# A change to a kernel

A Trainium2 kernel in Tile. Each change is traced through the code before it is run; then its result is given, and at the end why.

## The inputs

From the reference program:

~~~python
kernel_name = 'mk_prb_d2_jaxref_r4_4eaf77'
~~~

The reference program's inputs, by name, type and shape:

~~~text
L0_attn_x: float32 [8, 512, 256]
L0_attn_W_qkv: float32 [256, 768]
L0_attn_b_qkv: float32 [768]
L0_ffn_centroids: float32 [8, 256]
L0_ffn_ln_g: float32 [8, 256]
L0_ffn_ln_b: float32 [8, 256]
L0_ffn_w1: float32 [8, 1024, 256]
L0_ffn_b1: float32 [8, 1024]
L0_ffn_w2: float32 [8, 256, 1024]
L0_ffn_b2: float32 [8, 256]
L1_attn_Wqkv_w: float32 [768, 256]
L1_attn_Wqkv_b: float32 [768]
L1_attn_conv_w: float32 [256, 256, 3]
L1_attn_conv_b: float32 [256]
L1_attn_out_w: float32 [256, 256]
L1_attn_out_b: float32 [256]
L1_ffn_U1: float32 [256, 64]
L1_ffn_V1: float32 [64, 1024]
L1_ffn_b1: float32 [1024]
L1_ffn_U2: float32 [1024, 64]
L1_ffn_V2: float32 [64, 256]
L1_ffn_b2: float32 [256]
~~~

## The kernel

This version passes the check below. Parts that the changes do not touch are left out, as marked.

~~~python
from contextlib import ExitStack
import concourse.bass as bass
import concourse.tile as tile
from concourse import mybir
from concourse.bass import IndirectOffsetOnAxis
from concourse.masks import make_identity, make_upper_triangular
from concourse._compat import with_exitstack
F32 = mybir.dt.float32
BF16 = mybir.dt.bfloat16
I32 = mybir.dt.int32
AF = mybir.ActivationFunctionType
ALU = mybir.AluOpType
AX = mybir.AxisListType
ET = mybir.EngineType
PSUM = bass.MemoryType.PSUM
DRAM = bass.MemoryType.DRAM
P = 128
NB = 8
S = 512
D = 256
NC = S // P
NT = NB * NC
HG = 4
HD = 16
PH = 32
NE = 8
FF = 1024
NFC = FF // P
EPS = 1e-5
NEG = -1e30
TB = 256
NBLK = NB * S // TB + NE - 1
RANK = 64
STEPS = (8, 6)
LEAD = (12, 12)
EARLY = 4
MOE_PER_STEP = 2.08
LAG = 7
O_W1 = 0
O_W2 = O_W1 + 2 * FF
O_G = O_W2 + NFC * D
O_B = O_G + 2
O_B1 = O_B + 2
O_B2 = O_B1 + NFC
ROW = O_B2 + D
FIRST = (
# ... lines 47 to 49 left out
SECOND = (
# ... lines 51 to 53 left out
THIRD = (
# ... lines 55 to 57 left out
SC_SEQ = (
# ... lines 59 to 62 left out
MX_SEQ = (
# ... lines 64 to 66 left out
AV_AT = (
# ... lines 68 to 70 left out
    def __init__(self, t):
        self.t = t
class Work:
    def __init__(self):
        self.due = []
        self.n = 0
        self.stream = iter(())
        self.gate = 0
        self.room = 0.0
    def add(self, earliest, deadline, cost, fn):
        self.due.append((deadline, self.n, earliest, cost, fn))
        self.n += 1
        self.due.sort(key=lambda d: d[:2])
    def first(self):
        while self.due and self.due[0][0] < 0:
            self.due.pop(0)[4]()
    def fill(self, t, per_step, most):
        self.room = min(self.room + per_step, 2 * per_step)
        n = 0
        while True:
            ready = [d for d in self.due if d[2] <= t]
            forced = ready and ready[0][0] <= t
            if not forced and (n == most or self.room <= 0):
                return
            if ready and ready[0][0] <= t + 4:
                d = ready[0]
            else:
                cost = next(self.stream, None) if self.gate <= t else None
                if isinstance(cost, At):
                    self.gate = cost.t
                    continue
                if cost is not None:
                    self.room -= cost
                    continue
                if not ready:
                    return
                d = ready[0]
# ... lines 108 to 111 left out
    def drain(self):
        while self.due:
            self.due.pop(0)[4]()
        for _ in self.stream:
            pass
@with_exitstack
def block_kernel(ctx: ExitStack, tc: tile.TileContext, x, a0_wqk, a0_bqk, a0_wv, a0_bv, cent, experts,
# ... lines 119 to 121 left out
    xr = x.rearrange("b (c p) d -> b p c d", p=P)
    outr = out.rearrange("b (c p) d -> b p c d", p=P)
    const = ctx.enter_context(tc.tile_pool(name="const", bufs=1))
    big = ctx.enter_context(tc.tile_pool(name="big", bufs=NB))
    work = ctx.enter_context(tc.tile_pool(name="work", bufs=2))
    small = ctx.enter_context(tc.tile_pool(name="small", bufs=4))
    psum = ctx.enter_context(tc.tile_pool(name="psum", bufs=1, space=PSUM))
    dram = ctx.enter_context(tc.tile_pool(name="dram", bufs=1, space=DRAM))
    acc = []
    for b in range(NB):
        a = big.tile([P, NC, D], F32, tag="acc", name=f"acc{b}")
        nc.sync.dma_start(out=a, in_=xr[b])
        acc.append(a)
    ident = const.tile([P, P], F32, name="ident")
    make_identity(nc, ident)
    ident_bf = const.tile([P, P], BF16, name="ident_bf")
    nc.vector.tensor_copy(ident_bf, ident)
    mask_t = const.tile([P, 2 * P], BF16, name="mask_t")
    nc.gpsimd.memset(mask_t, 0.0)
    for i in range(2):
        half = mask_t[:, i * P : (i + 1) * P]
        nc.gpsimd.affine_select(
            out=half, in_=half, pattern=[[1, P]], compare_op=ALU.is_ge, fill=NEG, base=0, channel_multiplier=-1
        )
    vbuf = []
    def value_buffer(pool):
        v = pool.tile([P, NC, 16, PH], F32, name=f"v{len(vbuf)}", bufs=1)
        nc.gpsimd.memset(v, 0.0)
        nc.gpsimd.memset(v[:, :, :, HD : HD + 1], 1.0)
        vbuf.append(v)
    for _ in range(2):
        value_buffer(const)
    banks = [psum.tile([P, S], F32, name=f"bank{i}") for i in range(8)]
    rings = {}
    def share_banks(**kinds):
        rings.update({k: list(v) for k, v in kinds.items()})
    def bank(kind="mm"):
        rings[kind].append(rings[kind].pop(0))
        return rings[kind][-1]
    def banks_first():
        share_banks(mx=banks[:4], mm=banks[4:])
    def banks_alone():
        share_banks(mx=banks[:3], sc=banks[3:6], av=banks[6:7], mm=banks[7:])
    def banks_last():
        share_banks(sc=banks[:5], av=banks[6:7], mm=banks[5:6] + banks[7:])
    def banks_experts():
        share_banks(mx=banks[:2], sc=banks[4:6], av=banks[6:7], mm=banks[2:4] + banks[7:])
    class Norms:
        def __init__(self, pool, bs, nm, twice):
            self.bs, self.nm, self.twice = bs, nm, twice
            n = len(bs) * NC
            self.mv = pool.tile([P, n, 2], F32, name=f"mv{nm}", bufs=1)
            self.rs = pool.tile([P, 2 if twice else 1, n], F32, name=f"rs{nm}", bufs=1)
            self.rs1 = pool.tile([P, n], F32, name=f"rs1{nm}", bufs=1) if twice else None
            self.nm2 = pool.tile([P, n], F32, name=f"nn{nm}", bufs=1) if twice else None
            self.nm_t = pool.tile([P, n], F32, name=f"nm{nm}", bufs=1)
        def stats(self, i, chunks=range(NC)):
            src = acc[self.bs[i]]
            st = small.tile([P, NC, 6], F32, tag="st", name=f"st{self.nm}_{i}_{chunks[0]}")
            for c in chunks:
                nc.vector.bn_stats(st[:, c, :], src[:, c, :])
                nc.vector.bn_aggr(self.mv[:, i * NC + c, :], st[:, c, :])
        def close(self):
            rs = self.rs
            nc.vector.tensor_scalar(rs[:, 0, :], self.mv[:, :, 1], EPS, None, ALU.add)
            if self.twice:
                nc.vector.tensor_scalar(rs[:, 1, :], self.mv[:, :, 1], 1.0 + EPS, EPS * EPS, ALU.mult, ALU.add)
            nc.scalar.activation(rs, rs, AF.Sqrt)
            nc.vector.reciprocal(rs, rs)
            if self.twice:
                nc.vector.scalar_tensor_tensor(self.nm2, self.mv[:, :, 0], -1.0, rs[:, 1, :], ALU.mult, ALU.mult)
                nc.vector.tensor_scalar(self.rs1, rs[:, 0, :], 1.0, None, ALU.add)
            nc.vector.scalar_tensor_tensor(self.nm_t, self.mv[:, :, 0], -1.0, rs[:, 0, :], ALU.mult, ALU.mult)
        def norm(self, i, dst, chunks=range(NC)):
            for c in chunks:
                n = i * NC + c
                nc.scalar.activation(
                    dst[:, c, :], acc[self.bs[i]][:, c, :], AF.Identity, bias=self.nm_t[:, n : n + 1],
                    scale=self.rs[:, 0, n : n + 1],
                )
    def to_features(src, dst, off, k, nm, eng=None):
        ps = bank()
        for c in range(NC):
            nc.tensor.transpose(ps[:, c * P : (c + 1) * P], src[:, c, k * P : (k + 1) * P], ident)
        if k == 0 and eng is None:
            nc.vector.tensor_copy(dst[:, k, off : off + S], ps)
        else:
            nc.scalar.copy(dst[:, k, off : off + S], ps)
    row_i = const.tile([P, 2], I32, name="row_i")
    nc.gpsimd.iota(row_i[:, 0:1], pattern=[[0, 1]], base=0, channel_multiplier=1)
    nc.vector.tensor_scalar(row_i[:, 1:2], row_i[:, 0:1], HD, None, ALU.bitwise_and)
    rows = const.tile([P, 2], F32, name="rows")
    nc.vector.tensor_scalar(rows[:, 0:1], row_i[:, 1:2], 0, None, ALU.is_equal)
    nc.vector.tensor_scalar(rows[:, 1:2], row_i[:, 1:2], 0, None, ALU.is_gt)
    def take(ps, half, bias, dst, eng):
        if eng == "v":
            nc.vector.tensor_scalar(dst, ps, rows[:, half : half + 1], bias[:, half : half + 1], ALU.mult, ALU.add)
        else:
            nc.scalar.activation(
                dst, ps, AF.Identity, bias=bias[:, half : half + 1], scale=rows[:, half : half + 1]
            )
    def project(w, col, src, nm):
        ps = bank()
        for k in range(2):
            nc.tensor.matmul(
                ps, lhsT=w[:, k, col : col + P], rhs=src[:, k, :], start=(k == 0), stop=(k == 1)
            )
        return ps
    def values(w, bias, src, dst, h, nm):
        ps = bank()
        for j in range(2):
            c = 2 * h + j
            for k in range(2):
                nc.tensor.matmul(
                    ps[:, j * D : (j + 1) * D],
                    lhsT=src[:, k, c * P : (c + 1) * P],
                    rhs=w[:, k, :],
                    start=(k == 0),
                    stop=(k == 1),
                )
        for j in range(2):
            nc.vector.tensor_tensor(
                dst[:, 2 * h + j, :, 0:HD],
                ps[:, j * D : (j + 1) * D].rearrange("p (h d) -> p h d", d=HD),
                bias.rearrange("p (h d) -> p h d", d=HD),
                ALU.add,
            )
    class Job:
        def __init__(self, nm, causal, scale, v, g, done, pool):
            self.nm, self.causal, self.scale, self.v, self.g, self.done = nm, causal, scale, v, g, done
            self.pool = pool
            self.q = self.k = None
            self.m = None
            self.seq = int(causal)
            self.shift_row = (HD, 0)[g % 2]
            self.e = {}
            self.av = None
        def scores(self, i):
            blocks, pr = MX_SEQ[self.causal][i]
            if i == 0:
                self.m = small.tile([P, NC, 4, 1], F32, tag="m", name=f"m{self.nm}")
            heads = [bank("mx") for _ in range(2)]
            parts, at = [], 0
            for qc in blocks:
                nk = (qc + 1) * P if self.causal else S
                parts.append((qc, at, nk))
                at += nk
            mm = [
                [
                    lambda h=h, qc=qc, at=at, nk=nk: nc.tensor.matmul(
                        heads[h % 2][:, at : at + nk],
                        lhsT=self.q[h * PH : (h + 1) * PH, qc * P : (qc + 1) * P],
                        rhs=self.k[h * PH : (h + 1) * PH, :nk],
                        start=True,
                        stop=True,
                    )
                    for h in (2 * pr, 2 * pr + 1)
                ]
                for qc, at, nk in reversed(parts)
            ]
            def after():
                for h in (2 * pr, 2 * pr + 1):
                    for qc, at, nk in parts:
                        src = heads[h % 2][:, at : at + nk]
                        if not self.causal:
                            nc.vector.tensor_reduce(self.m[:, qc, h, :], src, AX.X, ALU.max, negate=True)
                            continue
                        junk = l1.tile([P, S], BF16, tag="junk", name=f"jk{self.nm}_{qc}_{h}", bufs=1)
                        nc.vector.tensor_tensor_reduce(
                            out=junk[:, :nk], in0=src, in1=cmask[:, S - nk :], scale=1.0, scalar=-3e38,
                            op0=ALU.add, op1=ALU.max, accum_out=self.m[:, qc, h, :],
                        )
            return mm, after
        def shift(self):
            ps = bank()
            nc.tensor.transpose(ps[0 : 4 * NC, 0:P], self.m.rearrange("p c h o -> p (c h o)"), ident)
            mT = small.tile([4 * NC, P], F32, tag="mT", name=f"mT{self.nm}")
            if self.causal:
                nc.vector.tensor_scalar(mT, ps[0 : 4 * NC, 0:P], -1.0, None, ALU.mult)
            else:
                nc.vector.tensor_copy(mT, ps[0 : 4 * NC, 0:P])
            for c in range(NC):
                nc.sync.dma_start(out=self.q[self.shift_row : P : PH, c * P : (c + 1) * P], in_=mT[4 * c : 4 * c + 4, :])
        def exps(self, i):
            blocks, pr = SC_SEQ[self.seq][i]
            heads = [bank("sc") for _ in range(2)]
            parts, at = [], 0
            for kc in blocks:
                lo = kc * P if self.causal else 0
                parts.append((kc, at, lo))
                at += S - lo
            mm = [
                [
                    lambda h=h, kc=kc, at=at, lo=lo: nc.tensor.matmul(
                        heads[h % 2][:, at : at + S - lo],
                        lhsT=self.k[h * PH : (h + 1) * PH, kc * P : (kc + 1) * P],
                        rhs=self.q[h * PH : (h + 1) * PH, lo:],
                        start=kc == blocks[-1],
                        stop=not self.causal,
                    )
                    for h in (2 * pr, 2 * pr + 1)
                ]
                for kc, at, lo in reversed(parts)
            ]
            n = at
            def after():
                if self.causal:
                    for h in range(2):
                        nc.tensor.matmul(
                            heads[h][:, : len(blocks) * P], lhsT=ident_bf, rhs=mask_t[:, : len(blocks) * P],
                            start=False, stop=True,
                        )
                e = self.pool.tile(
                    [P, 2, n], F32, tag=f"e{blocks[0]}" if self.causal else "e", name=f"e{self.nm}_{i}",
                    bufs=3 if self.causal else 4,
                )
                for h in range(2):
                    nc.scalar.activation(e[:, h, :], heads[h][:, :n], AF.Exp, scale=self.scale)
                for kc, at, lo in parts:
                    self.e[kc, pr] = e[:, :, at : at + S - lo]
            return mm, after
        def attend(self, kc, first, last):
            if first:
                self.av = bank("av")
            lo = kc * P if self.causal else 0
            es = [self.e.pop((kc, pr)) for pr in range(2)]
            for h in range(4):
                nc.tensor.matmul(
                    self.av[h * PH : (h + 1) * PH, lo:],
                    lhsT=self.v[:, kc, 4 * self.g + h, :],
                    rhs=es[h // 2][:, h % 2, :],
                    start=first,
                    stop=last,
                )
    def run(jobs, work_of, layer, per_step, most):
        steps, lead = STEPS[layer], LEAD[layer]
        end = steps * len(jobs)
        if layer == 1:
            for job in jobs[-(lead // steps) :]:
                job.seq = 2
        attends = {}
        for j, job in enumerate(jobs):
            av_at = AV_AT[job.seq]
            for i, blocks in av_at.items():
                attends.setdefault(lead + steps * j + i, []).append((job, blocks, i == max(av_at)))
        def attend(t):
            for job, blocks, last in attends.pop(t, ()):
                for kc in blocks:
                    job.attend(kc, kc == 0, last and kc == blocks[-1])
                if last:
                    job.done(job, t)
        work_of.first()
        for t in range(max(attends) + 1):
            work_of.t = t
# ... lines 376 to 378 left out
            if t >= lead or layer == 1:
                maxima = (t,)
            else:
                maxima = (t, t + 1) if t % 2 == 0 else ()
            scores = (t - lead,) if t < end else (t - lead, t - lead + 1) if (t - end) % 2 == 0 else ()
            if t == end:
                banks_last()
            for at, call in [(i, Job.scores) for i in maxima] + [(i, Job.exps) for i in scores]:
                j, i = divmod(at, steps)
                if 0 <= j < len(jobs):
                    m, a = call(jobs[j], i)
                    mm.append(m)
# ... lines 391 to 395 left out
            for f in after:
                f()
            work_of.fill(t, per_step, most)
            attend(t)
        work_of.drain()
    fgs, yns, norms_of = {}, {}, {}
    def second(pieces):
        for p in pieces.split():
# ... lines 404 to 407 left out
            if do == "s":
                first = b < EARLY
                bs = range(EARLY) if first else range(EARLY, NB)
                if bs[0] not in norms_of:
                    norms_of[bs[0]] = Norms(mid, bs, "dc"[first], False)
            n = norms_of.get(0 if b < EARLY else EARLY)
            if do == "g":
                fgs[b] = mid.tile([P, NC, D], F32, tag="fg", name=f"fg{b}", bufs=2)
                for c in range(NC):
                    t = b * NC + c
                    nc.gpsimd.indirect_dma_start(
                        out=fgs[b][:, c, :],
                        out_offset=None,
                        in_=fs_d[:, :],
                        in_offset=IndirectOffsetOnAxis(ap=pos_i[:, t : t + 1], axis=0),
                    )
            elif do in "+P":
                for c in range(2) if do == "+" else range(2, NC):
                    t = b * NC + c
                    a = acc[b][:, c, :]
                    nc.vector.scalar_tensor_tensor(
                        a, fgs[b][:, c, :], alpha[:, t : t + 1], a, ALU.mult, ALU.add
                    )
            elif do in "sS":
                n.stats(n.bs.index(b), range(2) if do == "s" else range(2, NC))
            elif do in "nN":
                if do == "n":
                    yns[b] = work.tile([P, NC, D], F32, tag="o", name=f"yn{b}")
                n.norm(n.bs.index(b), yns[b], range(2) if do == "n" else range(2, NC))
            else:
                t = big.tile([P, 2, S], F32, tag="xT", name=f"yT{b}")
# ... lines 439 to 442 left out
    pos_i = const.tile([P, NT], I32, name="pos_i")
    alpha = const.tile([P, NT], F32, name="alpha")
    wrow_i = const.tile([P, NBLK], I32, name="wrow_i")
    hs_d = dram.tile([NBLK * TB, D], F32, name="hs_d")
    fs_d = dram.tile([NBLK * TB, D], F32, name="fs_d")
    xT1 = []
    mids = ExitStack()
    mid = mids.enter_context(tc.tile_pool(name="mid", bufs=1, side="right"))
    u1_sb = mid.tile([P, 2, 2, RANK], F32, name="u1_sb")
    v1_sb = mid.tile([P, FF], F32, name="v1_sb")
    v2_sb = mid.tile([P, D], F32, name="v2_sb")
    fb1_sb = mid.tile([P, NFC], F32, name="fb1_sb")
    u2_sb = mid.tile([P, NFC, RANK], F32, name="u2_sb")
    ob_sb = const.tile([P, D], F32, name="ob_sb")
    def load_ffn():
        for i in range(2):
            r = slice(i * RANK, (i + 1) * RANK)
            nc.sync.dma_start(out=u1_sb[:, :, i, :], in_=u1)
            nc.sync.dma_start(out=v1_sb[r, :], in_=v1)
            nc.sync.dma_start(out=v2_sb[r, :], in_=v2)
        nc.sync.dma_start(out=fb1_sb, in_=f_b1)
        nc.sync.dma_start(out=u2_sb, in_=u2)
    with ExitStack() as l0:
        w0 = l0.enter_context(tc.tile_pool(name="w0", bufs=1))
        q0 = l0.enter_context(tc.tile_pool(name="q0", bufs=4))
        wqk0 = w0.tile([P, 2, 2 * D], F32, name="wqk0")
        nc.scalar.dma_start(out=wqk0, in_=a0_wqk)
        bqk0 = w0.tile([P, 4, 2], F32, name="bqk0")
        nc.scalar.dma_start(out=bqk0, in_=a0_bqk)
        wv0 = w0.tile([P, 2, D], F32, name="wv0")
        nc.scalar.dma_start(out=wv0, in_=a0_wv)
        bv0 = w0.tile([P, D], F32, name="bv0")
        nc.scalar.dma_start(out=bv0, in_=a0_bv)
        cent_sb = w0.tile([P, 2, PH], F32, name="cent_sb")
# ... lines 477 to 479 left out
        pre = later.enter_context(tc.tile_pool(name="pre", bufs=1))
        aff = pre.tile([P, NT, NE], F32, name="aff")
        zeros = pre.tile([P, 2 * D], F32, name="zeros")
        nc.gpsimd.memset(zeros, 0.0)
        hs_z = hs_d.rearrange("(n p r) d -> n p (r d)", p=P, r=2)
        h0 = []
        firsts0 = {}
        def first_norm(norms, i):
            b = norms.bs[i]
            xn = work.tile([P, NC, D], F32, tag="o", name=f"xn{b}")
            norms.norm(i, xn)
            h = pre.tile([P, NC, D], F32, tag="h0", name=f"h0_{b}", bufs=NB)
            for c in range(NC):
                n = i * NC + c
                nc.gpsimd.tensor_scalar(
                    h[:, c, :], acc[b][:, c, :], norms.rs[:, 1, n : n + 1], norms.nm2[:, n : n + 1],
                    ALU.mult, ALU.add,
                )
                firsts0[b, c] = norms, n
            h0.append(h)
            return xn
        def first_sum(b, c):
            norms, n = firsts0[b, c]
            a = acc[b][:, c, :]
            nc.gpsimd.tensor_scalar(a, a, norms.rs1[:, n : n + 1], norms.nm_t[:, n : n + 1], ALU.mult, ALU.add)
        def first_features(b, xn):
            t = big.tile([P, 2, S], F32, tag="xT", name=f"xT{b}")
            for k in range(2):
                to_features(xn, t, 0, k, f"a{b}", "s")
            xT.append(t)
        def affinities(b):
            ps = bank()
            for k in range(2):
                for c in range(NC):
                    nc.tensor.matmul(
                        ps[c * PH : (c + 1) * PH, 0:P],
                        lhsT=cent_sb[:, k, :],
# ... lines 517 to 520 left out
            affT = pre.tile([P, P], F32, tag="affT", name=f"affT{b}", bufs=2)
            nc.scalar.copy(affT, ps[:, 0:P])
            ps = bank()
            nc.tensor.transpose(ps[:, 0:P], affT, ident)
            nc.vector.tensor_copy(
                aff[:, b * NC : (b + 1) * NC, :], ps[:, 0:P].rearrange("p (c e) -> p c e", e=PH)[:, :, :NE]
            )
        def pt(shape, name, tag=None, bufs=1):
            return pre.tile(shape, F32, name=name, tag=tag or name, bufs=bufs)
# ... lines 530 to 554 left out
        def routing():
# ... lines 556 to 618 left out
            nc.vector.tensor_scalar(wrow, wrow, float(NE - 1), float(P), ALU.min, ALU.mult)
            nc.vector.tensor_scalar(wrow, wrow, iota_p, None, ALU.add)
            nc.vector.tensor_copy(wrow_i, wrow)
            for t in range(NT):
                nc.gpsimd.indirect_dma_start(
                    out=hs_d[:, :],
                    out_offset=IndirectOffsetOnAxis(ap=pos_i[:, t : t + 1], axis=0),
                    in_=h0[t // NC][:, t % NC, :],
                    in_offset=None,
                )
                first_sum(t // NC, t % NC)
                yield At(todo.t + 1)
        class Block:
            def __init__(self, moe, n):
                self.moe, self.n = moe, n
                self.w = moe.tile([P, ROW], F32, tag="w", name=f"w{n}")
                nc.gpsimd.indirect_dma_start(
                    out=self.w[:, :],
                    out_offset=None,
                    in_=experts,
                    in_offset=IndirectOffsetOnAxis(ap=wrow_i[:, n : n + 1], axis=0),
                )
                self.hs = moe.tile([P, TB // P, D], F32, tag="hs", name=f"hs{n}", bufs=1)
# ... lines 642 to 644 left out
            def features(self):
                n, w = self.n, self.w
                ps = bank()
                for k in range(2):
                    for j in range(TB // P):
                        nc.tensor.transpose(
                            ps[:, k * TB + j * P : k * TB + (j + 1) * P], self.hs[:, j, k * P : (k + 1) * P], ident
                        )
                self.hsT = self.moe.tile([P, 2, TB], F32, tag="hsT", name=f"hsT{n}", bufs=1)
                for k in range(2):
                    nc.vector.tensor_scalar(
# ... lines 656 to 658 left out
                        w[:, O_B + k : O_B + k + 1],
                        ALU.mult,
                        ALU.add,
                    )
            def hidden(self, f2):
                n, w = self.n, self.w
                if f2 == 0:
                    self.hT = self.moe.tile([P, NFC, TB], F32, tag="hT", name=f"hT{n}", bufs=1)
                ps = bank()
                for i in range(2):
                    fc = 2 * f2 + i
                    for k in range(2):
                        nc.tensor.matmul(
                            ps[:, i * TB : (i + 1) * TB],
                            lhsT=w[:, O_W1 + k * FF + fc * P : O_W1 + k * FF + (fc + 1) * P],
# ... lines 674 to 677 left out
                for i in range(2):
                    fc = 2 * f2 + i
                    b1c = w[:, O_B1 + fc : O_B1 + fc + 1]
                    if i == 0:
                        nc.scalar.activation(self.hT[:, fc, :], ps[:, i * TB : (i + 1) * TB], AF.Relu, bias=b1c)
                    else:
                        nc.vector.tensor_scalar(
                            self.hT[:, fc, :], ps[:, i * TB : (i + 1) * TB], b1c, 0.0, ALU.add, ALU.max
                        )
            def output(self, j):
                n, w = self.n, self.w
                ps = bank()
                for fc in range(NFC):
                    nc.tensor.matmul(
                        ps[:, 0:D],
                        lhsT=self.hT[:, fc, j * P : (j + 1) * P],
# ... lines 694 to 697 left out
                if j == 0:
                    self.f = self.moe.tile([P, TB // P, D], F32, tag="f", name=f"f{n}", bufs=1)
# ... lines 700 to 704 left out
        def stream():
            of = {b: (n, i) for n in norms for i, b in enumerate(n.bs)}
            xns = {}
            def stats(b):
                of[b][0].stats(of[b][1])
            def norm(b):
                xns[b] = first_norm(*of[b])
            def features(b):
                first_features(b, xns.pop(b))
            def close(i):
                norms[i].close()
# ... lines 716 to 725 left out
            moe = later.enter_context(tc.tile_pool(name="moe", bufs=2, reuse_waits="tile"))
            load_ffn()
            nc.sync.dma_start(out=ob_sb, in_=out_b)
            fb2_sb = work.tile([P, D], F32, tag="og", name="fb2_sb")
            nc.sync.dma_start(out=fb2_sb, in_=f_b2)
            nc.gpsimd.tensor_tensor(ob_sb, ob_sb, fb2_sb, ALU.add)
            nxt = Block(moe, 0)
            yield At(todo.t + 5)
# ... lines 734 to 754 left out
        def l0_done(job, t):
            tr = work.tile([P, 16, PH], F32, tag="av_sb", name=f"avt{job.nm}")
            nc.vector.transpose(tr, job.av.rearrange("p (a s) -> p s a", s=16))
            rec = small.tile([P, 16, 1], F32, tag="rec", name=f"rec{job.nm}")
            nc.vector.reciprocal(rec, tr[:, :, HD : HD + 1])
            o = work.tile([P, D], F32, tag="og", name=f"og{job.nm}")
            nc.vector.tensor_tensor(
                o.rearrange("p (s d) -> p s d", d=HD), tr[:, :, 0:HD], rec.to_broadcast([P, 16, HD]), ALU.mult
            )
            a = acc[job.b][:, job.g, :]
            nc.gpsimd.tensor_tensor(a, a, o, ALU.add)
        jobs = []
        for b in range(NB):
            for g in range(HG):
                job = Job(f"0_{b}_{g}", False, 1.0, vbuf[b % 2], g, l0_done, q0)
                job.b = b
                jobs.append(job)
        def l0_project(i, which):
            b, g = divmod(i, HG)
            c = 2 * which + g // 2
            ps = project(wqk0, c * P, xT[b], f"{'qk'[which]}0_{i}")
            for n in range(2):
                job = jobs[i + n]
                t = q0.tile([P, S], F32, tag="qk"[which], name=f"{'qk'[which]}{job.nm}")
                take(ps, n, bqk0[:, c, :], t, "vs"[which])
                if which == 0:
                    job.q = t
                else:
                    job.k = t
        for i, job in enumerate(jobs):
            t0 = STEPS[0] * i
            if i % 2 == 0:
                for which in range(2):
                    todo.add(t0 - 5, t0 - 5 + which, 1.75, lambda i=i, which=which: l0_project(i, which))
            if job.g == 0:
                for h in range(2):
# ... lines 791 to 795 left out
        banks_first()
        norms = [Norms(pre, bs, nm, True) for bs, nm in (((0,), "a"), ((1, 2, 3), "b"), ((4, 5, 6, 7), "e"))]
        norms[0].stats(0)
        norms[0].close()
        first_features(0, first_norm(norms[0], 0))
        for i in range(2):
            norms[1].stats(i)
        todo.stream = stream()
        run(jobs, todo, 0, MOE_PER_STEP, 99)
        later.close()
    w1p = ctx.enter_context(tc.tile_pool(name="w1p", bufs=1, reuse_waits="tile"))
    def load(shape, src, name):
        t = w1p.tile(shape, F32, name=name)
        nc.sync.dma_start(out=t, in_=src)
        return t
    bqk1 = load([P, 4, 2], a1_bqk, "bqk1")
    wqk1 = load([P, 2, 2 * D], a1_wqk, "wqk1")
    wv1 = load([P, 2, D], a1_wv, "wv1")
    bv1 = load([P, D], a1_bv, "bv1")
    cw_sb = load([P, 2, 3, D], conv_w, "cw_sb")
    cb_sb = load([P, 2, 2], conv_b, "cb_sb")
    ow_sb = load([P, 2, D], out_w, "ow_sb")
    with tc.tile_pool(name="ffn", bufs=1, side="right", reuse_waits="tile") as ffn:
        def ffn_in(b):
            ps = bank()
            for k in range(2):
                nc.tensor.matmul(
                    ps, lhsT=u1_sb[:, k, :, :].rearrange("p i r -> p (i r)"), rhs=xT1[b][:, k, :],
                    start=(k == 0), stop=(k == 1),
                )
            pT = ffn.tile([P, S], F32, tag="pT", name=f"pT{b}", bufs=2)
            nc.vector.tensor_copy(pT, ps)
            return pT
        def ffn_hidden(b, c2, pT):
            ps = [bank("hidden") for _ in range(2)]
            for i in range(2):
                fc, r = 2 * c2 + i, slice(i * RANK, (i + 1) * RANK)
                nc.tensor.matmul(
                    ps[i], lhsT=v1_sb[r, fc * P : (fc + 1) * P], rhs=pT[r, :], start=True, stop=True
                )
            hT = ffn.tile([P, 2, S], F32, tag="hT", name=f"gT{b}_{c2}", bufs=3)
            for i in range(2):
                fc = 2 * c2 + i
                nc.scalar.activation(
                    hT[:, i, :], ps[i], AF.Gelu_apprx_tanh, bias=fb1_sb[:, fc : fc + 1]
                )
            return hT
        def ffn_rank(pq, c2, hT):
            for i in range(2):
                nc.tensor.matmul(
                    pq[i * RANK : (i + 1) * RANK, :], lhsT=u2_sb[:, 2 * c2 + i, :], rhs=hT[:, i, :],
                    start=(c2 == 0), stop=(c2 == NFC // 2 - 1),
                )
        def ffn_out(b, pq):
            qT = ffn.tile([P, S], F32, tag="qT", name=f"fqT{b}", bufs=2)
            nc.vector.tensor_copy(qT, pq)
            for h in range(2):
                ps = bank()
                for j in range(2):
                    c = 2 * h + j
                    nc.tensor.matmul(
                        ps[:, j * D : (j + 1) * D], lhsT=qT[:, c * P : (c + 1) * P], rhs=v2_sb, start=True, stop=True
                    )
                a = acc[b][:, 2 * h : 2 * h + 2, :].rearrange("p c d -> p (c d)")
                nc.vector.tensor_tensor(a, a, ps, ALU.add)
# ... lines 861 to 864 left out
        pairs = [(b, c2) for b in range(NB) for c2 in range(NFC // 2)]
        pq = None
        out_of = None
        for n, (b, c2) in enumerate(pairs):
            if c2 == 1 and b + 1 < NB:
                pTs[b + 1] = ffn_in(b + 1)
            second(next(late, ""))
            if n + 1 < len(pairs):
                nb, nc2 = pairs[n + 1]
                ahead.append((nb, nc2, ffn_hidden(nb, nc2, pTs[nb])))
# ... lines 875 to 878 left out
            if c2 == NFC // 2 - 1:
                ffn_out(b, pq)
    mids.close()
    banks_alone()
    l1 = ctx.enter_context(tc.tile_pool(name="l1", bufs=2, reuse_waits="tile"))
    q1 = ctx.enter_context(tc.tile_pool(name="q1", bufs=5, reuse_waits="tile"))
    ctxT = []
    for i in range(2):
        t = l1.tile([P, 2, S + 2], F32, tag=f"ctxT{i}", name=f"ctxT{i}", bufs=1)
        nc.gpsimd.memset(t[:, :, 0:1], 0.0)
        nc.gpsimd.memset(t[:, :, S + 1 : S + 2], 0.0)
        ctxT.append(t)
    cmask = l1.tile([P, S], F32, name="cmask", bufs=1)
    nc.gpsimd.memset(cmask, 0.0)
    nc.gpsimd.affine_select(
        out=cmask[:, S - P :], in_=cmask[:, S - P :], pattern=[[-1, P]], compare_op=ALU.is_ge, fill=NEG, base=0,
        channel_multiplier=1,
    )
    value_buffer(l1)
    o1 = {}
    todo1 = Work()
    def l1_project(n, which):
        b, g = divmod(n, HG)
        c = 2 * which + g // 2
        ps = project(wqk1, c * P, xT1[b], f"{'qk'[which]}1_{n}")
        for i in range(2):
            job = firsts[n + i]
            t = q1.tile(
                [P, S], F32, tag="qk"[which], name=f"{'qk'[which]}{job.nm}", bufs=(8, 12)[which]
            )
            take(ps, i, bqk1[:, c, :], t, "vs"[which])
            if which == 0:
                job.q = t
            else:
                job.k = t
    def convolve(n, half):
        b, g = divmod(n, HG)
        c = g // 2
        lo, w = half * S // 2, S // 2
        ps = bank()
        for k in range(2):
            for tap in range(3):
                nc.tensor.matmul(
                    ps[:, :w],
                    lhsT=cw_sb[:, k, tap, c * P : (c + 1) * P],
                    rhs=ctxT[b % 2][:, k, tap + lo : tap + lo + w],
                    start=(k == 0 and tap == 0),
                    stop=(k == 1 and tap == 2),
                )
        for i in range(2):
            job = seconds[n + i]
            if half == 0:
                job.q = q1.tile([P, S], F32, tag="q", name=f"q{job.nm}", bufs=8)
                job.k = firsts[n + i].k
            take(ps[:, :w], i, cb_sb[:, c, :], job.q[:, lo : lo + w], "v")
    def to_tokens(job, av_sb):
        ps = bank()
        for qc in range(NC):
            nc.tensor.transpose(ps[:, qc * P : (qc + 1) * P], av_sb[:, qc * P : (qc + 1) * P], ident)
        pv = ps.rearrange("p (c h r) -> p c h r", h=4, r=PH)
        rec = small.tile([P, NC, 4, 1], F32, tag="rec", name=f"rec{job.nm}")
        nc.vector.reciprocal(rec, pv[:, :, :, HD : HD + 1])
        nc.vector.tensor_tensor(
            job.o[:, :, 64 * job.g : 64 * job.g + 64].rearrange("p c (h d) -> p c h d", d=HD),
            pv[:, :, :, 0:HD],
            rec.to_broadcast([P, NC, 4, HD]),
            ALU.mult,
        )
    def l1_done(job, t):
        if job.g == 0:
            o1[job.key, job.b] = work.tile([P, NC, D], F32, tag="o", name=f"o{job.nm}")
        job.o = o1[job.key, job.b]
        av_sb = work.tile([P, S], F32, tag="av_sb", name=f"avs{job.nm}")
        nc.scalar.copy(av_sb, job.av)
# ... lines 953 to 955 left out
        b, o = job.b, job.o
        if job.key == 1:
            for k in range(2):
                todo1.add(t + 2 + k, t + 2 + k, 0.5, lambda k=k: to_features(o, ctxT[b % 2], 1, k, f"d{b}"))
            return
        cT = l1.tile([P, 2, S], F32, tag="cT", name=f"cT{b}", bufs=1)
        for k in range(2):
            todo1.add(t + 2 + k, t + 5, 0.5, lambda k=k: to_features(o, cT, 0, k, f"e{b}"))
        def project_out(h):
            ps = bank()
            for j in range(2):
                c = 2 * h + j
                for k in range(2):
                    nc.tensor.matmul(
                        ps[:, j * D : (j + 1) * D],
                        lhsT=cT[:, k, c * P : (c + 1) * P],
# ... lines 972 to 975 left out
            nc.vector.tensor_tensor(
                acc[b][:, 2 * h : 2 * h + 2, :].rearrange("p c d -> p (c d)"),
                acc[b][:, 2 * h : 2 * h + 2, :].rearrange("p c d -> p (c d)"),
                ps,
                ALU.add,
            )
            if h == 1:
                nc.sync.dma_start(out=outr[b], in_=acc[b])
        for h in range(2):
            todo1.add(t + 6, t + 12 + h, 1.75, lambda h=h: project_out(h))
    firsts, seconds, jobs = [], [], []
    def l1_job(key, n):
        b, g = divmod(n, HG)
        if key == 1 and g == 0:
            nc.gpsimd.tensor_tensor(acc[b], acc[b], ob_sb.unsqueeze(1).to_broadcast([P, NC, D]), ALU.add)
        job = Job(f"{key}_{b}_{g}", True, 0.25, vbuf[b % 3], g, l1_done, l1)
        job.b, job.key = b, key
        job.t0 = t0 = STEPS[1] * len(jobs)
        jobs.append(job)
        todo1.add(t0 + STEPS[1], t0 + STEPS[1] + 1, 0.2, job.shift)
        if key == 1:
            firsts.append(job)
            if n % 2 == 0:
                for which in range(2):
                    todo1.add(t0 - 6, t0 - 3 + which, 1.75, lambda which=which: l1_project(n, which))
            if g == 0:
                for h in range(2):
                    todo1.add(
                        t0 + 1, t0 + LEAD[1] + h, 1.75, lambda h=h: values(wv1, bv1, xT1[b], job.v, h, f"1_{b}")
                    )
        else:
            seconds.append(job)
            ready = firsts[b * HG + HG - 1].t0 + LEAD[1] + max(AV_AT[1]) + 5
            if n % 2 == 0:
                for half in range(2):
                    todo1.add(
                        max(t0 - 8 + half, ready), t0 - 4 + half, 2.6, lambda half=half: convolve(n, half)
                    )
    for n in range(NB * HG + LAG):
# ... lines 1015 to 1019 left out
def _pairs(a):
    return a.reshape(*a.shape[:-1], 2, 2, 4, HD).swapaxes(-3, -2).reshape(*a.shape[:-1], D)
def _halves(b, np, one=0):
    h = _pairs(b).reshape(2, 4, 2, HD)
    out = np.zeros((2, 4, 2, HD, 2), b.dtype)
    for i in range(2):
        out[:, :, i, :, i] = h[:, :, i]
        out[:, :, 1 - i, 0, i] = one
    return out.reshape(2, P, 2).transpose(1, 0, 2)
def _rows(a):
    return a.reshape(2, P, -1).transpose(1, 0, 2)
def _layout(i, np):
    def qkv(w, b):
        wqk = np.concatenate([_pairs(w[:, :D]), _pairs(w[:, D : 2 * D])], axis=1)
        bqk = np.concatenate([_halves(b[:D], np), _halves(b[D : 2 * D], np, 1)], axis=1)
        return _rows(wqk), bqk, _rows(w[:, 2 * D :]), wide(b[2 * D :])
    def wide(a):
        return np.broadcast_to(a[None, :], (P, a.shape[0]))
    g = {k: np.asarray(v) for k, v in i.items()}
    a0 = qkv(g["L0_attn_W_qkv"], g["L0_attn_b_qkv"])
    a1 = qkv(g["L1_attn_Wqkv_w"].T, g["L1_attn_Wqkv_b"])
    def per_part(a):
        return a.reshape(NE, -1, P).transpose(0, 2, 1)
    experts = np.concatenate(
        [
# ... lines 1045 to 1048 left out
            per_part(g["L0_ffn_b1"]),
            np.broadcast_to(g["L0_ffn_b2"][:, None, :], (NE, P, D)),
        ],
        axis=2,
# ... lines 1053 to 1072 left out
def kernel(**inputs):
    import numpy as np
    import concourse.bacc as bacc
    from concourse.bass_utils import run_bass_kernel_spmd as run
    nc = bacc.Bacc("TRN2", target_bir_lowering=False, num_devices=1)
    arrays, args = {}, []
    for name, a in _layout(inputs, np).items():
        a = np.ascontiguousarray(a)
        arrays[f"in_{name}"] = a
        args.append(nc.dram_tensor(f"in_{name}", a.shape, mybir.dt.from_np(a.dtype), kind="ExternalInput").ap())
    args.append(nc.dram_tensor("out_0", (NB, S, D), F32, kind="ExternalOutput").ap())
# ... lines 1084 to 1088 left out
~~~

## The check

Each version is built for the chip and then run in the instruction-level simulator with its race detector on. The run must end, and the outputs must be finite and agree with the reference within bounds. A version can fail by a data race, a semaphore race, a deadlock, NaN or inf, wrong values, a read of memory that it has not written, or a refusal by the build. The simulator fills memory that was never written with NaN and refuses most reads of bytes that still belong to an earlier tile. Tile gives a tile its slot at its first write; tiles of one tag take their slots in the order in which the code first writes them, while other ready work may be reordered; a deadlock over slots is found when the kernel is built.

## Change 1, to the kernel above

~~~diff
--- before.py
+++ after.py
@@ -134,15 +134,6 @@
         acc.append(a)
     ident = const.tile([P, P], F32, name="ident")
     make_identity(nc, ident)
-    ident_bf = const.tile([P, P], BF16, name="ident_bf")
-    nc.vector.tensor_copy(ident_bf, ident)
-    mask_t = const.tile([P, 2 * P], BF16, name="mask_t")
-    nc.gpsimd.memset(mask_t, 0.0)
-    for i in range(2):
-        half = mask_t[:, i * P : (i + 1) * P]
-        nc.gpsimd.affine_select(
-            out=half, in_=half, pattern=[[1, P]], compare_op=ALU.is_ge, fill=NEG, base=0, channel_multiplier=-1
-        )
     vbuf = []
     def value_buffer(pool):
         v = pool.tile([P, NC, 16, PH], F32, name=f"v{len(vbuf)}", bufs=1)
@@ -213,7 +204,9 @@
     rows = const.tile([P, 2], F32, name="rows")
     nc.vector.tensor_scalar(rows[:, 0:1], row_i[:, 1:2], 0, None, ALU.is_equal)
     nc.vector.tensor_scalar(rows[:, 1:2], row_i[:, 1:2], 0, None, ALU.is_gt)
-    def take(ps, half, bias, dst, eng):
+    less_rows = const.tile([P, 2], F32, name="less_rows")
+    nc.vector.tensor_scalar(less_rows, rows, -1.0, None, ALU.mult)
+    def take(ps, half, bias, dst, eng, rows=rows):
         if eng == "v":
             nc.vector.tensor_scalar(dst, ps, rows[:, half : half + 1], bias[:, half : half + 1], ALU.mult, ALU.add)
         else:
@@ -288,7 +281,7 @@
                             continue
                         junk = l1.tile([P, S], BF16, tag="junk", name=f"jk{self.nm}_{qc}_{h}", bufs=1)
                         nc.vector.tensor_tensor_reduce(
-                            out=junk[:, :nk], in0=src, in1=cmask[:, S - nk :], scale=1.0, scalar=-3e38,
+                            out=junk[:, :nk], in0=src, in1=cmask[:, S - nk :], scale=-1.0, scalar=-3e38,
                             op0=ALU.add, op1=ALU.max, accum_out=self.m[:, qc, h, :],
                         )
             return mm, after
@@ -296,10 +289,7 @@
             ps = bank()
             nc.tensor.transpose(ps[0 : 4 * NC, 0:P], self.m.rearrange("p c h o -> p (c h o)"), ident)
             mT = small.tile([4 * NC, P], F32, tag="mT", name=f"mT{self.nm}")
-            if self.causal:
-                nc.vector.tensor_scalar(mT, ps[0 : 4 * NC, 0:P], -1.0, None, ALU.mult)
-            else:
-                nc.vector.tensor_copy(mT, ps[0 : 4 * NC, 0:P])
+            nc.vector.tensor_copy(mT, ps[0 : 4 * NC, 0:P])
             for c in range(NC):
                 nc.sync.dma_start(out=self.q[self.shift_row : P : PH, c * P : (c + 1) * P], in_=mT[4 * c : 4 * c + 4, :])
         def exps(self, i):
@@ -316,8 +306,8 @@
                         heads[h % 2][:, at : at + S - lo],
                         lhsT=self.k[h * PH : (h + 1) * PH, kc * P : (kc + 1) * P],
                         rhs=self.q[h * PH : (h + 1) * PH, lo:],
-                        start=kc == blocks[-1],
-                        stop=not self.causal,
+                        start=True,
+                        stop=True,
                     )
                     for h in (2 * pr, 2 * pr + 1)
                 ]
@@ -325,18 +315,21 @@
             ]
             n = at
             def after():
-                if self.causal:
-                    for h in range(2):
-                        nc.tensor.matmul(
-                            heads[h][:, : len(blocks) * P], lhsT=ident_bf, rhs=mask_t[:, : len(blocks) * P],
-                            start=False, stop=True,
-                        )
                 e = self.pool.tile(
                     [P, 2, n], F32, tag=f"e{blocks[0]}" if self.causal else "e", name=f"e{self.nm}_{i}",
                     bufs=3 if self.causal else 4,
                 )
                 for h in range(2):
+                    if self.causal:
+                        first = heads[h][:, : len(blocks) * P]
+                        nc.scalar.activation(first, first, AF.Relu)
                     nc.scalar.activation(e[:, h, :], heads[h][:, :n], AF.Exp, scale=self.scale)
+                if self.causal:
+                    diag = e[:, :, : len(blocks) * P].rearrange("p h (b q) -> p h b q", q=P)
+                    nc.gpsimd.affine_select(
+                        out=diag, in_=diag, pattern=[[0, 2], [0, len(blocks)], [1, P]], compare_op=ALU.is_ge,
+                        fill=0.0, base=0, channel_multiplier=-1,
+                    )
                 for kc, at, lo in parts:
                     self.e[kc, pr] = e[:, :, at : at + S - lo]
             return mm, after
@@ -809,11 +802,13 @@
         nc.sync.dma_start(out=t, in_=src)
         return t
     bqk1 = load([P, 4, 2], a1_bqk, "bqk1")
+    nc.vector.tensor_scalar(bqk1[:, 0:2, :], bqk1[:, 0:2, :], -1.0, None, ALU.mult)
     wqk1 = load([P, 2, 2 * D], a1_wqk, "wqk1")
     wv1 = load([P, 2, D], a1_wv, "wv1")
     bv1 = load([P, D], a1_bv, "bv1")
     cw_sb = load([P, 2, 3, D], conv_w, "cw_sb")
     cb_sb = load([P, 2, 2], conv_b, "cb_sb")
+    nc.vector.tensor_scalar(cb_sb, cb_sb, -1.0, None, ALU.mult)
     ow_sb = load([P, 2, D], out_w, "ow_sb")
     with tc.tile_pool(name="ffn", bufs=1, side="right", reuse_waits="tile") as ffn:
         def ffn_in(b):
@@ -891,7 +886,7 @@
     cmask = l1.tile([P, S], F32, name="cmask", bufs=1)
     nc.gpsimd.memset(cmask, 0.0)
     nc.gpsimd.affine_select(
-        out=cmask[:, S - P :], in_=cmask[:, S - P :], pattern=[[-1, P]], compare_op=ALU.is_ge, fill=NEG, base=0,
+        out=cmask[:, S - P :], in_=cmask[:, S - P :], pattern=[[-1, P]], compare_op=ALU.is_ge, fill=-NEG, base=0,
         channel_multiplier=1,
     )
     value_buffer(l1)
@@ -906,7 +901,7 @@
             t = q1.tile(
                 [P, S], F32, tag="qk"[which], name=f"{'qk'[which]}{job.nm}", bufs=(8, 12)[which]
             )
-            take(ps, i, bqk1[:, c, :], t, "vs"[which])
+            take(ps, i, bqk1[:, c, :], t, "vs"[which], (less_rows, rows)[which])
             if which == 0:
                 job.q = t
             else:
@@ -930,7 +925,7 @@
             if half == 0:
                 job.q = q1.tile([P, S], F32, tag="q", name=f"q{job.nm}", bufs=8)
                 job.k = firsts[n + i].k
-            take(ps[:, :w], i, cb_sb[:, c, :], job.q[:, lo : lo + w], "v")
+            take(ps[:, :w], i, cb_sb[:, c, :], job.q[:, lo : lo + w], "v", less_rows)
     def to_tokens(job, av_sb):
         ps = bank()
         for qc in range(NC):
@@ -988,7 +983,7 @@
         b, g = divmod(n, HG)
         if key == 1 and g == 0:
             nc.gpsimd.tensor_tensor(acc[b], acc[b], ob_sb.unsqueeze(1).to_broadcast([P, NC, D]), ALU.add)
-        job = Job(f"{key}_{b}_{g}", True, 0.25, vbuf[b % 3], g, l1_done, l1)
+        job = Job(f"{key}_{b}_{g}", True, -0.25, vbuf[b % 3], g, l1_done, l1)
         job.b, job.key = b, key
         job.t0 = t0 = STEPS[1] * len(jobs)
         jobs.append(job)
~~~

### Trace

1. Hunks in order.
 - Removes `ident_bf` and `mask_t` from `const`, with their Pool and Vector writers.
 - Adds `less_rows` [P, 2], and gives `take` a `rows=rows` parameter.
 - `tensor_tensor_reduce` goes to `scale=-1.0` (output `self.m`, scratch `junk`).
 - `shift` now always copies PSUM into `mT`.
 - `exps` matmuls use `start=True, stop=True` in the "sc" banks.
 - `after` loses the mask matmuls. It gains an in-place PSUM `Relu` and an `affine_select` on the `e` tile (tags `e{blocks[0]}`, bufs 3).
 - `bqk1[:, 0:2, :]` and `cb_sb` are negated in place.
 - `cmask` fill becomes `-NEG`.
 - Both layer-1 q `take` calls pass `less_rows`.
 - The layer-1 `Job` scale becomes -0.25.

2. Removed names. `ident_bf` and `mask_t` are read in the printed lines only by the removed matmuls in `after`. `BF16` and `NEG` keep their uses in `junk` and `cmask`. Removing the mask matmuls takes away PE accesses to the bank. The waits that remain are between the score matmuls and ScalarE, and Tile derives those from the accesses.

3. Who writes `less_rows`? `nc.vector.tensor_scalar(less_rows, rows, -1.0, None, ALU.mult)` follows both column writes of `rows`, so all 2 columns are written before any `take`. The default `rows=rows` is evaluated at the `def`, after `rows` exists. Layer 0 and `l1_project` with `which=1` still get +1/0. `(less_rows, rows)[which]` gives -1/0 for q only. `less_rows` is [P, 2] F32 and is sliced to [P, 1], a legal pointer scalar.

4. Bias signs. For q, `c = 2 * which + g // 2` with `which=0` is 0 or 1, exactly `bqk1[:, 0:2, :]`. For k, c is 2 or 3, which is untouched, so the 1 that `_halves(..., np, 1)` places for k survives. `take` then yields q' = -ps*row - b = -q. On the rows of the other half, q' is 0 times a value minus 0, still zero. For `convolve`, `cb_sb[:, c, :]` with c in {0, 1} covers the whole negated tile and feeds only q. `job.k = firsts[n + i].k` keeps k positive. Each bias has one in-place negation, after its load and before its uses, so it cannot be applied twice.

5. Can the early Vector negations deadlock? Each waits for its `load` DMA, which waits for the old owner of the space in layer 0. That work precedes it in the code and needs neither `bqk1` nor `cb_sb`. No cycle forms, and no new slot is claimed.

6. Maxima. `scores` now gives PSUM = -s, where s = q·k; the shift row of q' is zero at that time, so k's row of ones adds nothing. The reduce has `in0=src`, `in1=cmask`, `op0=ALU.add`, `scale=-1.0`, `op1=ALU.max`. Is the scale applied after the add? If so, a visible element gives -(-s + 0) = s, and a masked one gives -(-s + 1e30) = about -1e30. The max from -3e38 is then max(s). If the scale acted on `in0` first, a masked element would be s + 1e30 and the maximum would be wrong. The Trainium skill does not say. The call carries one scale for the product of `op0`, and the flipped fill fits that form; this remains the main uncertainty. For qc=0, `nk`=128 and `cmask[:, 384:]` is the triangle. For qc=3, `nk`=512 and the triangle is its last 128 columns. Partition p keeps column j when p - j >= 0, the correct causal side. -1e30 also fits bf16 `junk`.

7. Shift. `m` is +max, the transpose puts rows (c, h) at 4c+h, and `mT` is copied unsigned. The DMA writes +max into `q[shift_row : P : PH]`. With k's 1 in that row, `exps` gives PSUM = max - s, which is at least 0 up to rounding for visible keys. Exp with -0.25 gives exp(0.25*(s - max)), the former value. Layer 0 has `negate=True` and its copy branch already, with scale 1.0 and q unnegated, so it is unchanged.

8. Which columns are diagonal? The `SC_SEQ` lines are left out. The removed matmul masked `heads[h][:, : len(blocks) * P]` with the triangle repeated per block, and that version passes, so those columns are the diagonals for every sequence. As an example, blocks (3, 1) have widths 128 and 384, starts 0 and 128, and diagonals at 0:128 and 128:256. A single block 0 has its diagonal at 0:128. The new code takes the same column range in each case.

9. Does a second `start=True` in one bank destroy the first block? With (3, 1), reversed order writes columns 128:512, then 0:128. Per the Trainium skill page on PSUM, `first_mm` clears the written bits of the bank, not its data. No matmul without `start` follows in that group now, so nothing depends on the cleared bits. Both column ranges keep their product. Heads 2pr and 2pr+1 use different banks, so the two row tiles do not meet in one bank.

10. In-place Relu. `first` is F32 in PSUM. ScalarE may read PSUM and write 4-byte elements there. It touches only the diagonal columns, which the matmuls wrote. A masked future key can have max - s negative, and exp(-0.25*negative) could be large; Relu turns it into 0, giving exp = 1, finite. Visible values lose only negative rounding residue. Is Relu before Exp on the same engine ordered? The skill warns that neighbouring same-engine instructions need a wait for read-after-write. Here the overlap on the bank tile is tracked by Tile, which generates the semaphores, and no critical section suppresses it.

11. The select. `e` is [P, 2, n] F32 in SBUF, legal for GpSimd, which could not have touched the PSUM bank. For two blocks, `diag` is [P, 2, 2, 128] with strides n, 128, 1. The pattern counts 2, 2, 128 match. With one block they are 2, 1, 128. The predicate is q - p >= 0, with keys on partitions and queries free. It keeps query >= key and writes 0.0 elsewhere, so the finite 1s become exact zeros. Three free dimensions plus partitions fit the four-dimensional operand form.

12. Who reads `e` next? Both Exp loops finish writing h=0 and h=1 in code order before the select. `self.e[kc, pr]` hands out views of the same tile, and `attend` reads those views later. Tile sees Exp to select to matmul on one tile, so PE cannot read unmasked data. Its first write is still Exp, so the slot order of `e` tags is unchanged. Slot release waits on the select and the attends. Pool's other layer-1 work, `acc[b]` plus `ob_sb`, does not wait on a later `e`, so no slot cycle arises. Columns of `e` outside `diag` are full visible blocks and need no mask.

13. Row sums. The ones column in `vbuf` sums the same `e`, so masked zeros count in neither numerator nor denominator. The key equal to the query is always kept, so `reciprocal(rec, ...)` has a positive denominator.

14. Weighing. No ordering, space, PSUM or sign fault was found. The residual risks are the place of `scale` in the reduce and acceptance of the four-dimensional select. The riskiest new access is the Pool rewrite of `e` between Exp and `attend`, closed by `diag` being a view of that tile ahead of `self.e[kc, pr] = e[...]`. The forecast is that the version passes.

Verdict before the run: it passes the check (chance of passing: 84 in 100).

### Result

The version passed the check. It also gave the right result on a Trainium2 chip.

## Why change 1 passed

A near version produced NaN or inf:

~~~text
NonfiniteError: dt.float32@bank3_104_set:[[512, 128], [1, 512]]_acted has 1 nonfinite elements, 0.00152587890625%
~~~

From that version to this one (the hunks that bear on the fault; 4 others are left out):

~~~diff
--- before.py
+++ after.py
@@ -29,5 +29,4 @@
 EPS = 1e-5
 NEG = -1e30
-BELOW = 64.0
 TB = 256
 NBLK = NB * S // TB + NE - 1
@@ -206,5 +205,7 @@
     nc.vector.tensor_scalar(rows[:, 0:1], row_i[:, 1:2], 0, None, ALU.is_equal)
     nc.vector.tensor_scalar(rows[:, 1:2], row_i[:, 1:2], 0, None, ALU.is_gt)
-    def take(ps, half, bias, dst, eng):
+    less_rows = const.tile([P, 2], F32, name="less_rows")
+    nc.vector.tensor_scalar(less_rows, rows, -1.0, None, ALU.mult)
+    def take(ps, half, bias, dst, eng, rows=rows):
         if eng == "v":
             nc.vector.tensor_scalar(dst, ps, rows[:, half : half + 1], bias[:, half : half + 1], ALU.mult, ALU.add)
@@ -281,5 +282,5 @@
                         junk = l1.tile([P, S], BF16, tag="junk", name=f"jk{self.nm}_{qc}_{h}", bufs=1)
                         nc.vector.tensor_tensor_reduce(
-                            out=junk[:, :nk], in0=src, in1=cmask[:, S - nk :], scale=1.0, scalar=-3e38,
+                            out=junk[:, :nk], in0=src, in1=cmask[:, S - nk :], scale=-1.0, scalar=-3e38,
                             op0=ALU.add, op1=ALU.max, accum_out=self.m[:, qc, h, :],
                         )
@@ -289,8 +290,5 @@
             nc.tensor.transpose(ps[0 : 4 * NC, 0:P], self.m.rearrange("p c h o -> p (c h o)"), ident)
             mT = small.tile([4 * NC, P], F32, tag="mT", name=f"mT{self.nm}")
-            if self.causal:
-                nc.vector.tensor_scalar(mT, ps[0 : 4 * NC, 0:P], -1.0, -BELOW, ALU.mult, ALU.add)
-            else:
-                nc.vector.tensor_copy(mT, ps[0 : 4 * NC, 0:P])
+            nc.vector.tensor_copy(mT, ps[0 : 4 * NC, 0:P])
             for c in range(NC):
                 nc.sync.dma_start(out=self.q[self.shift_row : P : PH, c * P : (c + 1) * P], in_=mT[4 * c : 4 * c + 4, :])
@@ -323,4 +321,7 @@
                 )
                 for h in range(2):
+                    if self.causal:
+                        first = heads[h][:, : len(blocks) * P]
+                        nc.scalar.activation(first, first, AF.Relu)
                     nc.scalar.activation(e[:, h, :], heads[h][:, :n], AF.Exp, scale=self.scale)
                 if self.causal:
@@ -899,5 +902,5 @@
                 [P, S], F32, tag="qk"[which], name=f"{'qk'[which]}{job.nm}", bufs=(8, 12)[which]
             )
-            take(ps, i, bqk1[:, c, :], t, "vs"[which])
+            take(ps, i, bqk1[:, c, :], t, "vs"[which], (less_rows, rows)[which])
             if which == 0:
                 job.q = t
@@ -981,5 +984,5 @@
         if key == 1 and g == 0:
             nc.gpsimd.tensor_tensor(acc[b], acc[b], ob_sb.unsqueeze(1).to_broadcast([P, NC, D]), ALU.add)
-        job = Job(f"{key}_{b}_{g}", True, 0.25, vbuf[b % 3], g, l1_done, l1)
+        job = Job(f"{key}_{b}_{g}", True, -0.25, vbuf[b % 3], g, l1_done, l1)
         job.b, job.key = b, key
         job.t0 = t0 = STEPS[1] * len(jobs)
~~~

The easiest place to break was the masked half of the diagonal blocks. The added mask matmuls are gone, so Exp now reads the raw score of future keys there, and `affine_select` zeroes them only afterwards. The row maximum covers visible keys alone, so a future key may lie far above it.

`nc.scalar.activation(first, first, AF.Relu)` keeps this finite. With q negated, PSUM holds max − s. Relu lifts a negative entry to 0, so Exp at −0.25 gives at most 1, and the select then writes 0.0. Visible entries are non-negative up to rounding, so no term is lost. Columns past the diagonal blocks hold visible keys only.

The near version has no Relu. It relies on `-BELOW`, so Exp computes exp(0.25·(s − max − 64)). fp32 overflows near exp(88.7), so a future key about 419 or more above the visible maximum gives inf. The message reports 1 nonfinite element, 0.0015% of 128 × 512 = 65,536, on `bank3`, which `banks_alone` puts in the "sc" ring; `_acted` makes the Exp result the likely place. The checker stops at that value, before the later select could count. The deciding rule, a finite activation result, comes from the message; the bound comes from the code.

The trace in hindsight. Step 10 decided it: Relu turns a negative max − s into 0, "giving exp = 1, finite". Step 14 names the Pool rewrite of `e` as "the riskiest new access"; the near version shows that the Relu guards the place that failed.

One false step, 12: "Pool's other layer-1 work, `acc[b]` plus `ob_sb`". Pool also runs the `ctxT` and `cmask` memsets, the `cmask` select and the memsets in `value_buffer(l1)`, all issued before the layer-1 jobs, so no slot cycle follows. Step 13 ends right for a weak reason: the kept key equal to the query may underflow to 0 in Exp, and it is the visible key at the row maximum, whose term is about 1, that keeps the denominator positive.

The pass settles step 6's doubt, `scale` acting after the add, and the other doubt of step 14, acceptance of the select's pattern. Step 8's (3, 1) is an example for the left-out `SC_SEQ`; the removed matmul's column range carries that step.

To carry over. When a causal mask moves from before Exp to after it, check that the masked scores are bounded before Exp, since the row maximum covers only visible keys; a fixed offset such as 64 is no bound, a clamp is.
